# A change to a kernel

A Trainium2 kernel in Tile for eight cores. Each change is traced through the code before it is run; then its result is given, and at the end why.

## The inputs

From the reference program:

~~~python
kernel_name = 'mk_conv_attn_hybrid_d2_conv_nchw512_r4_4c7895'
~~~

The reference program's inputs, by name, type and shape, before any split over the cores:

~~~text
x: bfloat16 [4, 128, 16, 16]
L0_conv_wq: bfloat16 [16, 128]
L0_conv_bq: bfloat16 [16]
L0_conv_wk: bfloat16 [16, 128]
L0_conv_bk: bfloat16 [16]
L0_conv_wv: bfloat16 [128, 128]
L0_conv_bv: bfloat16 [128]
L0_conv_gamma: bfloat16 [1]
L1_attn_Wk: bfloat16 [128, 128]
L1_attn_Wq: bfloat16 [128, 128]
L1_attn_Wv: bfloat16 [128, 128]
L1_ffn_gate_w: bfloat16 [8, 128]
L1_ffn_w1: bfloat16 [8, 512, 128]
L1_ffn_b1: bfloat16 [8, 512]
L1_ffn_w2: bfloat16 [8, 128, 512]
L1_ffn_b2: bfloat16 [8, 128]
~~~

## The kernel

This version passes the check below.

~~~python
import numpy as np
import ml_dtypes
import concourse.bass as bass
import concourse.tile as tile
from concourse import mybir
from concourse.libnrt import (
    PhysicalAddress,
    get_dma_mask_from_physical,
    logical_to_physical_core_id,
)
F32 = mybir.dt.float32
BF = mybir.dt.bfloat16
ACT = mybir.ActivationFunctionType
ALU = mybir.AluOpType
AX = mybir.AxisListType
GROUPS = [list(range(8))]
SHIFT = 0.25
def input_shard_spec():
    img = ("core_a", "core_b")
    return {
        "x": (img, None, None, None),
        "L1_ffn_b1": (("core_a", "core_b", "hbm"), None),
        "L1_ffn_w1": (("core_a", "core_b", "hbm"), None, None),
        "L1_ffn_w2": (("core_a", "core_b", "hbm"), None, None),
    }
def _consts():
    bf = ml_dtypes.bfloat16
    ident = np.eye(128, dtype=np.float32).astype(bf)
    p = np.arange(128)
    wp = (p // 16) % 2
    masks = np.stack([wp == 0, wp == 1], axis=1).astype(np.float32)
    return ident, masks
def kernel(tc: tile.TileContext, ins: dict, outs: list) -> None:
    nc = tc.nc
    out = outs[0]
    ident_np, masks_np = _consts()
    ident_d = nc.inline_tensor(ident_np, name="c_ident")
    masks_d = nc.inline_tensor(masks_np, name="c_masks")
    xd = ins["x"][:, :, :, :].rearrange("b c h w -> (b c) (h w)")
    mm = nc.tensor.matmul
    E_ = mybir.EngineType
    with (
        tc.sbuf_pool(name="sb", bufs=1) as sb,
        tc.sbuf_pool(name="wk2", bufs=2) as sb2,
        tc.sbuf_pool(name="wk4", bufs=4) as sb4,
        tc.psum_pool(name="pa", bufs=4) as pa,
        tc.psum_pool(name="pb", bufs=2) as pb,
        tc.psum_pool(name="pc", bufs=1) as pc,
        tc.psum_pool(name="pd", bufs=1) as pd,
        tc.manual_schedule(engines={E_.PE, E_.DVE, E_.Activation, E_.Pool, E_.SP}),
    ):
        def T_(shape, dt, name):
            return sb.tile(shape, dt, name=name)
        wq = T_([16, 128], BF, "wq")
        wk = T_([16, 128], BF, "wk")
        bq = T_([16, 1], BF, "bq")
        x = T_([128, 256], BF, "x")
        ident = T_([128, 128], BF, "ident")
        hp_mask = T_([128, 2], F32, "hp_mask")
        w1n = T_([128, 4, 128], BF, "w1n")
        w2n = T_([128, 512], BF, "w2n")
        wvn = T_([128, 128], BF, "wvn")
        bvz = T_([128, 128], BF, "bvz")
        gam = T_([128, 1], BF, "gam")
        Wq = T_([128, 128], BF, "Wq")
        Wk = T_([128, 128], BF, "Wk")
        Wv = T_([128, 128], BF, "Wv")
        gwn = T_([8, 128], BF, "gwn")
        b1 = T_([1, 512], BF, "b1")
        b1s = T_([1, 128], BF, "b1s")
        cen = T_([128, 128], BF, "cen")
        w1t = T_([128, 512], BF, "w1t")
        ident2 = T_([128, 128, 2], BF, "ident2")
        b2 = T_([128, 128], BF, "b2")
        combb = T_([128, 128], BF, "combb")
        ones = T_([128, 128], BF, "ones")
        eps = T_([128, 1], F32, "eps")
        wT = T_([128, 1024], BF, "wT")
        wall = T_([128, 8, 1024], BF, "wall")
        G = T_([128, 8, 128], BF, "G")
        va = T_([128, 2, 8, 17], BF, "va")
        xt1 = T_([128, 128], BF, "xt1")
        xt1o = T_([128, 128], BF, "xt1o")
        warm_n = [0]
        def warm(n, cols=512, pool=None, tag="d", tail=0):
            if not n:
                return
            warm_n[0] += 1
            w = (pool or pd).tile([128, 512], F32, name=f"warm{warm_n[0]}", tag=tag)
            for c in [cols] * n + [tail] * (tail > 0):
                mm(
                    w[:, 0:c],
                    lhsT=ones[:],
                    rhs=ones[:].unsqueeze(1).broadcast_to([128, 4, 128])[:, 0 : c // 128],
                    start=True,
                    stop=True,
                )
        nc.sync.dma_start(out=wq[:], in_=ins["L0_conv_wq"][:, :])
        nc.scalar.dma_start(out=wk[:], in_=ins["L0_conv_wk"][:, :])
        nc.gpsimd.dma_start(out=bq[:], in_=ins["L0_conv_bq"][:].unsqueeze(1))
        nc.sync.dma_start(out=x[:], in_=xd)
        nc.scalar.preload_act_table_set("natural_log_exp_and_others")
        nc.scalar.dma_start(out=ident[:], in_=ident_d[:, :])
        nc.sync.dma_start(out=wvn[:], in_=ins["L0_conv_wv"][:, :])
        nc.scalar.dma_start(out=w2n[:], in_=ins["L1_ffn_w2"][0, :, :])
        nc.sync.dma_start(out=w1n[:], in_=ins["L1_ffn_w1"][0, :, :].rearrange("(k p) d -> p k d", p=128))
        nc.vector.memset(ones[:], 1.0)
        nc.vector.memset(bvz[:], 0.0)
        nc.vector.memset(b1s[:], 1.0 / (128 * SHIFT))
        nc.vector.memset(eps[:], 1e-5)
        nc.vector.memset(b2[:], 0.0)
        nc.vector.memset(combb[:], 0.0)
        half = nc.vector.partition_id() % 2
        nc.gpsimd.dma_start(out=bvz[0:1, :], in_=ins["L0_conv_bv"][:].unsqueeze(0))
        nc.gpsimd.dma_start(out=gam[:], in_=ins["L0_conv_gamma"][:].unsqueeze(0).broadcast_to([128, 1]))
        nc.gpsimd.dma_start(out=hp_mask[:], in_=masks_d[:, :])
        nc.sync.dma_start(out=b1[:], in_=ins["L1_ffn_b1"][:, :])
        nc.sync.dma_start(out=Wk[:], in_=ins["L1_attn_Wk"][:, :])
        nc.sync.dma_start(out=Wq[:], in_=ins["L1_attn_Wq"][:, :])
        nc.sync.dma_start(out=Wv[:], in_=ins["L1_attn_Wv"][:, :])
        nc.sync.dma_start(out=gwn[:], in_=ins["L1_ffn_gate_w"][:, :])
        nc.sync.dma_start(out=b2[0:8, :], in_=ins["L1_ffn_b2"][:, :])
        warm(4, tail=384)
        m_ps = pa.tile([128, 256], F32, name="m_ps", tag="a")
        mm(m_ps[:, 0:128], lhsT=wq[:], rhs=wk[:], start=True, stop=True)
        M = T_([128, 128], BF, "M")
        nc.vector.tensor_copy(M[:], m_ps[:, 0:128])
        u_ps = pa.tile([128, 1], F32, name="u_ps", tag="a")
        mm(u_ps[:], lhsT=wk[:], rhs=bq[:], start=True, stop=True)
        u = T_([128, 1], F32, "u")
        nc.scalar.copy(u[:], u_ps[:])
        warm(1)
        v_ps = pb.tile([128, 4, 128], F32, name="v_ps", tag="b")
        q_ps = pa.tile([128, 16, 2, 8], F32, name="q_ps", tag="a")
        mm(q_ps[:], lhsT=M[:], rhs=x[:].rearrange("c (h p w) -> c h p w", h=16, p=2), start=True, stop=True)
        qs = T_([128, 4, 2, 16], BF, "qs")
        nc.vector.tensor_scalar(
            qs[:].rearrange("c w a h -> c h a w"),
            q_ps[:, :, bass.ds(half, 1), :].rearrange("c h o (a w) -> c h (o a) w", a=2),
            u[:, 0:1],
            None,
            op0=ALU.add,
        )
        t_ps = pd.tile([128, 128], BF, name="t_ps", tag="d")
        wvT = T_([128, 128], BF, "wvT")
        mm(v_ps[:], lhsT=ones[:], rhs=bvz[:].unsqueeze(1).broadcast_to([128, 4, 128]), start=True, stop=True, skip_group_check=True)
        nc.tensor.transpose(t_ps[:], wvn[:], ident[:])
        nc.scalar.copy(wvT[:], t_ps[:])
        exch = tc.collective(replica_groups=GROUPS, shared_outs=[xt1o[:], wall[:]], sems=2)
        cc1 = exch.__enter__()
        xp = x[:].rearrange("c (h g k) -> c k g h", h=16, g=4)
        xdup = T_([128, 4, 4, 2, 16], BF, "xdup")
        nc.gpsimd.tensor_copy(xdup[:, :, :, 0, :], xp)
        nc.gpsimd.tensor_copy(xdup[:, :, :, 1, :], xp)
        nc.gpsimd.tensor_scalar(cen[:], ident[:], -1.0 / 128, None, op0=ALU.add)
        xlp = T_([128, 2, 16, 4], BF, "xlp")
        nc.vector.tensor_copy(
            xlp[:].rearrange("c a v w -> c a w v"),
            x[:, bass.ds(half * 128, 128)].rearrange("c (a w v) -> c a w v", a=2, w=4),
        )
        A = T_([128, 4, 16, 4], BF, "A")
        E = pa.tile([128, 4, 16, 4], F32, name="E", tag="a")
        mg = T_([128, 2], F32, "mg")
        VT = T_([128, 2, 4, 128], BF, "VT")
        nc.vector.tensor_tensor(mg[:], hp_mask[:], gam[:].broadcast_to([128, 2]), op=ALU.mult)
        for kg in range(4):
            for wi in range(4):
                mm(
                    E[kg * 32 : kg * 32 + 32, :, :, wi],
                    lhsT=qs[:, wi].rearrange("c a h -> c (a h)"),
                    rhs=x[:, kg * 64 : kg * 64 + 64],
                    start=(wi == 0),
                    stop=True,
                    tile_position=(0, kg * 32),
                    skip_group_check=True,
                )
        mx = T_([128, 4, 4], BF, "mx")
        nc.vector.tensor_reduce(mx[:], E[:].rearrange("p k v w -> p k w v"), axis=AX.X, op=ALU.max, negate=True)
        def emit_v(ki):
            mm(
                v_ps[:, ki, :],
                lhsT=xdup[:, ki].rearrange("c g p h -> c (g p h)"),
                rhs=wvT[:],
                start=False,
                stop=True,
                skip_group_check=True,
            )
        for ki in range(4):
            emit_v(ki)
        mm(
            E[:],
            lhsT=ident[:],
            rhs=mx[:].unsqueeze(2).broadcast_to([128, 4, 16, 4]),
            start=False,
            stop=True,
            skip_group_check=True,
        )
        ex = T_([128, 4, 16, 4], BF, "ex")
        nc.scalar.activation(ex[:], E[:], ACT.Exp)
        sm = T_([128, 4, 4], F32, "sm")
        rc = T_([128, 4, 4], BF, "rc")
        nc.vector.tensor_reduce(sm[:], ex[:].rearrange("p k v w -> p k w v"), axis=AX.X, op=ALU.add)
        nc.scalar.activation(VT[:, 0], v_ps[:], ACT.Copy, scale=mg[:, 0:1])
        with nc.allow_low_precision(reason="softmax normaliser"):
            nc.vector.reciprocal(rc[:], sm[:])
        nc.scalar.activation(VT[:, 1], v_ps[:], ACT.Copy, scale=mg[:, 1:2])
        nc.vector.tensor_tensor(A[:], ex[:], rc[:].unsqueeze(2).broadcast_to([128, 4, 16, 4]), op=ALU.mult)
        TO = pc.tile([128, 512], F32, name="TO", tag="c")
        T = TO[:, 0:128]
        O01 = TO[:, 256:324].rearrange("n (h d) -> n h d", h=4)
        mm(T, lhsT=xlp[:].rearrange("c a v w -> c (a v w)"), rhs=ident[:], start=True, stop=True, skip_group_check=True)
        w1t_ps = pa.tile([128, 512], BF, name="w1t_ps", tag="a")
        w2t_ps = pb.tile([128, 512], BF, name="w2t_ps", tag="b")
        for k in range(4):
            nc.tensor.transpose(w1t_ps[:, k * 128 : k * 128 + 128], w1n[:, k, :], ident[:])
        warm(1)
        for k in range(4):
            nc.tensor.transpose(w2t_ps[:, k * 128 : k * 128 + 128], w2n[:, k * 128 : k * 128 + 128], ident[:])
        nc.scalar.copy(w1t[:], w1t_ps[:])
        for wh in range(2):
            for ki in range(4):
                mm(
                    TO[64 * wh : 64 * wh + 64, 0:128],
                    lhsT=A[:, ki].rearrange("p v w -> p (v w)"),
                    rhs=VT[:, wh, ki, :],
                    start=False,
                    stop=True,
                    tile_position=(0, 64 * wh),
                    skip_group_check=True,
                )
        w1c_ps = pb.tile([128, 512], F32, name="w1c_ps", tag="b")
        mm(w1c_ps[:], lhsT=cen[:], rhs=w1t[:], start=True, stop=True, skip_group_check=True)
        mm(w1c_ps[:], lhsT=b1s[:], rhs=b1[:], start=False, stop=True, skip_group_check=True)
        nc.gpsimd.memset(va[:], 1.0)
        nc.gpsimd.tensor_copy(ident2[:], ident[:].unsqueeze(2).broadcast_to([128, 128, 2]))
        nc.gpsimd.memset(G[:], 0.0)
        def ln_stats(src, n, name):
            st = T_([128, n, 6], F32, name + "_st")
            mv = T_([128, n, 2], F32, name + "_mv")
            for j in range(n):
                nc.vector.bn_stats(st[:, j, :], src[j])
            for j in range(n):
                nc.vector.bn_aggr(mv[:, j, :], st[:, j, :])
            return mv, ln_rstd(mv, n, name)
        def ln_rstd(mv, n, name):
            ln = T_([128, n], F32, name + "_ln")
            rs = T_([128, n], F32, name + "_rs")
            nc.scalar.activation(ln[:], mv[:, :, 1], ACT.Ln, bias=eps[:])
            nc.scalar.activation(rs[:], ln[:], ACT.Exp, scale=-0.5)
            return rs
        def ln_center(dst, src, mv, j):
            nc.vector.tensor_scalar(dst, src, mv[:, j, 0:1], None, op0=ALU.subtract)
        g_ps = pd.tile([128, 8], BF, name="g_ps", tag="d")
        nc.tensor.transpose(g_ps[:], gwn[:], ident[0:8, 0:8])
        warm(2, 512, pa, "a")
        mv1, rs1 = ln_stats([T], 1, "l1")
        xc1 = T_([128, 128], BF, "xc1")
        xn1 = T_([128, 128], BF, "xn1")
        xt1_ps = pd.tile([128, 128], BF, name="xt1_ps", tag="d")
        ln_center(xc1[:], T, mv1, 0)
        gwT = T_([128, 8], BF, "gwT")
        nc.scalar.copy(gwT[:], g_ps[:])
        nc.scalar.copy(wT[:, 0:512], w1c_ps[:])
        nc.vector.tensor_scalar(xn1[:], xc1[:], rs1[:, 0:1], None, op0=ALU.mult)
        nc.tensor.transpose(xt1_ps[:], xn1[:], ident[:])
        warm(1, 256, pa, "a")
        nc.vector.tensor_copy(xt1[:], xt1_ps[:])
        for arm in tc.SwitchCoreId([mybir.EngineType.Pool], n=128):
            me = arm.logical % 8
            a_, b_ = (logical_to_physical_core_id(arm.logical - me + r, arm.node_id_4) for r in (me, me ^ 1))
            dst = PhysicalAddress.from_phys(b_, node_id=arm.node_id_4)
            mask = get_dma_mask_from_physical(a_, b_)
            cc1.remote_dma(
                xt1o[:],
                xt1[:],
                remote_sem=cc1.sems[0],
                pid=dst.pnc,
                routing_id=dst.rid,
                dma_engine_mask=mask,
            )
            cc1.wait_inc(
                cc1.sems[0], bin(get_dma_mask_from_physical(b_, a_)).count("1"), acquire=[xt1o[:]]
            )
        xch = [xt1, xt1o]
        kp = pa.tile([128, 128], F32, name="kp", tag="a")
        mm(kp[:], lhsT=Wk[:], rhs=xt1[:], start=True, stop=True)
        q2 = T_([128, 2, 128], BF, "q2")
        kb = T_([128, 2, 128], BF, "kb")
        def emit_q(j):
            qp = pd.tile([128, 128], F32, name="qp", tag="d")
            mm(qp[:], lhsT=Wq[:], rhs=xch[j][:], start=True, stop=True)
            nc.scalar.copy(q2[:, j], qp[:])
        def emit_va(j):
            vp = pb.tile([128, 128], F32, name="vp", tag="b")
            mm(vp[:], lhsT=xch[j][:], rhs=Wv[:], start=True, stop=True)
            nc.scalar.copy(va[:, j, :, 0:16], vp[:].rearrange("m (h d) -> m h d", h=8))
        emit_q(0)
        nc.vector.tensor_tensor(
            kb[:],
            kp[:].unsqueeze(1).broadcast_to([128, 2, 128]),
            hp_mask[:].unsqueeze(2).broadcast_to([128, 2, 128]),
            op=ALU.mult,
        )
        emit_va(0)
        nc.vector.tensor_copy(wT[:, 512:1024], w2t_ps[:])
        inc = cc1.remote_dma_broadcast_einops(wall[:], wT[:], remote_sem=cc1.sems[1], repeat="R p f -> S p R f")
        cc1.wait_inc(cc1.sems[1], inc, acquire=[wall[:]])
        exch.__exit__(None, None, None)
        S, nm, D, ST, AT = [], [], [], {}, {}
        def emit_S(g, j):
            r = slice(32 * g, 32 * g + 32)
            if j == 0:
                S.append(pa.tile([128, 2, 2, 128], F32, name="S", tag="a"))
            for hp in range(2):
                mm(
                    S[g][:, hp, j],
                    lhsT=kb[r, hp, :],
                    rhs=q2[r, j],
                    start=(j == 0 and hp == 0),
                    stop=True,
                    tile_position=(32 * g, 0),
                    skip_group_check=True,
                )
        nmh = T_([128, 4, 2, 2], F32, "nmh")
        def emit_mx(g, j):
            nc.vector.tensor_reduce(nmh[:, g, j], S[g][:, :, j], axis=AX.X, op=ALU.max, negate=True)
        for g in range(4):
            emit_S(g, 0)
        for g in range(4):
            emit_mx(g, 0)
        def emit_ST(g, mt):
            r = slice(32 * g, 32 * g + 32)
            if mt == 0:
                ST[g] = (pb if g < 2 else pa).tile([128, 2, 2, 128], F32, name="ST", tag="b" if g < 2 else "a")
            mm(
                ST[g][:, mt],
                lhsT=q2[r, mt],
                rhs=kb[r, :, :],
                start=(mt == 0),
                stop=True,
                tile_position=(32 * g, 0),
                skip_group_check=True,
            )
        warm(2)
        emit_q(1)
        for g in range(4):
            emit_S(g, 1)
        emit_va(1)
        for g in range(4):
            n_ = T_([128, 2], F32 if g < 3 else BF, f"nm{g}")
            emit_mx(g, 1)
            nc.vector.tensor_tensor(n_[:], nmh[:, g, 0], nmh[:, g, 1], op=ALU.min)
            if g == 3:
                d_ = T_([128, 128, 2], BF, f"D{g}")
                nc.vector.tensor_tensor(d_[:], ident2[:], n_[:].unsqueeze(1).broadcast_to([128, 128, 2]), op=ALU.mult)
                D.append(d_[:].rearrange("p n h -> p h n"))
            else:
                d_ = T_([128, 2, 128], BF, f"D{g}")
                nc.gpsimd.tensor_tensor(d_[:, 0], ident[:], n_[:, 0:1].broadcast_to([128, 128]), op=ALU.mult)
                if g < 2:
                    nc.scalar.activation(d_[:, 1], ident[:], ACT.Copy, scale=n_[:, 1:2])
                else:
                    nc.vector.tensor_scalar(d_[:, 1], ident[:], n_[:, 1:2], None, op0=ALU.mult)
                D.append(d_[:])
            nm.append(n_)
        def emit_sh(g):
            mm(
                ST[g][:],
                lhsT=ones[:],
                rhs=D[g].unsqueeze(1).broadcast_to([128, 2, 2, 128]),
                start=False,
                stop=True,
                skip_group_check=True,
            )
            at_ = sb2.tile([128, 2, 2, 128], BF, name="AT", tag="AT")
            nc.scalar.activation(at_[:], ST[g][:], ACT.Exp, scale=0.25)
            AT[g] = at_
        def emit_O(g):
            O, h0 = (O01, 0) if g < 2 else (O23[:], 4)
            for hp in range(2):
                for mt in range(2):
                    mm(
                        O[:, 2 * g + hp - h0, :],
                        lhsT=AT[g][:, mt, hp, :],
                        rhs=va[:, mt, 2 * g + hp, :],
                        start=(mt == 0),
                        stop=(mt == 1),
                    )
        rec = T_([128, 8], F32, "rec")
        at = T_([128, 8, 16], F32, "at")
        t2 = T_([128, 128], F32, "t2")
        st2 = T_([128, 2, 6], F32, "st2")
        def emit_t2(i, O, h0, h1):
            cs = slice(16 * h0, 16 * h1)
            nc.vector.reciprocal(rec[:, h0:h1], O[:, :, 16])
            nc.vector.tensor_tensor(
                at[:, h0:h1],
                O[:, :, 0:16],
                rec[:, h0:h1].unsqueeze(2).broadcast_to([128, h1 - h0, 16]),
                op=ALU.mult,
            )
            nc.vector.tensor_tensor(t2[:, cs], at[:, h0:h1].rearrange("n h d -> n (h d)"), T[:, cs], op=ALU.add)
            nc.vector.bn_stats(st2[:, i, :], t2[:, cs])
        for g in range(2):
            for mt in range(2):
                emit_ST(g, mt)
        for mt in range(2):
            emit_ST(2, mt)
        emit_sh(0)
        for mt in range(2):
            emit_ST(3, mt)
        emit_sh(1)
        emit_sh(2)
        emit_O(0)
        emit_sh(3)
        emit_O(1)
        emit_t2(0, O01, 0, 4)
        O23 = pd.tile([128, 4, 17], F32, name="O23", tag="d")
        emit_O(2)
        warm(1, 512, pb, "b")
        emit_O(3)
        emit_t2(1, O23[:], 4, 8)
        warm(7, 512, pb, "b")
        mv2 = T_([128, 1, 2], F32, "mv2")
        nc.vector.bn_aggr(mv2[:, 0, :], st2[:])
        rs2 = ln_rstd(mv2, 1, "l2")
        nc.scalar.preload_act_table(ACT.Gelu)
        xc2 = T_([128, 128], BF, "xc2")
        xn2 = T_([128, 128], BF, "xn2")
        ln_center(xc2[:], t2[:], mv2, 0)
        nc.vector.tensor_scalar(xn2[:], xc2[:], rs2[:, 0:1], None, op0=ALU.mult)
        xt2_ps = pd.tile([128, 128], BF, name="xt2_ps", tag="d")
        nc.tensor.transpose(xt2_ps[:], xn2[:], ident[:])
        xt2 = T_([128, 128], BF, "xt2")
        xs2 = T_([128, 128], BF, "xs2")
        nc.vector.tensor_scalar(xs2[:], xt2_ps[:], SHIFT, None, op0=ALU.add)
        nc.vector.tensor_copy(xt2[:], xt2_ps[:])
        H = {}
        def emit_h(e):
            H[e] = pa.tile([128, 4, 128], F32, name="H", tag="a")
            for k in range(4):
                mm(
                    H[e][:, k, :],
                    lhsT=wall[:, e, k * 128 : k * 128 + 128],
                    rhs=xs2[:],
                    start=True,
                    stop=True,
                    skip_group_check=True,
                )
        hg = {}
        def emit_gelu(e, k0=0, k1=4):
            if e not in hg:
                hg[e] = sb4.tile([128, 4, 128], BF, name="hg", tag="hg")
            nc.scalar.activation(hg[e][:, k0:k1], H[e][:, k0:k1], ACT.Gelu)
        y = {}
        def emit_y(e):
            y[e] = (pd if e % 3 == 2 else pb).tile([128, 128], F32, name="y", tag="d" if e % 3 == 2 else "b")
            for k in range(4):
                mm(
                    y[e][:],
                    lhsT=hg[e][:, k, :],
                    rhs=wall[:, e, 512 + k * 128 : 512 + k * 128 + 128],
                    start=(k == 0),
                    stop=(k == 3),
                )
        acc = [t2, None]
        def emit_acc(e):
            last = e >= 4
            nxt = T_([128, 128], BF if last else F32, f"acc{e}")
            i = e % 2
            if acc[i] is None:
                nc.vector.tensor_scalar(nxt[:], y[e][:], comb[:, e : e + 1], None, op0=ALU.mult)
            else:
                nc.vector.scalar_tensor_tensor(
                    nxt[:], y[e][:], comb[:, e : e + 1], acc[i][:], op0=ALU.mult, op1=ALU.add
                )
            acc[i] = nxt
        emit_h(0)
        gl_ps = pd.tile([128, 8], F32, name="gl_ps", tag="d")
        mm(gl_ps[:], lhsT=xt2[:], rhs=gwT[:], start=True, stop=True)
        emit_gelu(0)
        emit_h(1)
        emit_h(2)
        emit_h(3)
        top = T_([128, 8], F32, "top")
        nc.vector.max(top[:], gl_ps[:])
        dv = T_([128, 1], F32, "dv")
        nc.vector.tensor_tensor(dv[:], top[:, 0:1], top[:, 1:2], op=ALU.subtract)
        th = T_([128, 1], F32, "th")
        nc.scalar.activation(th[:], dv[:], ACT.Tanh, scale=0.5)
        emit_gelu(1)
        hsel = T_([128, 8], F32, "hsel")
        nc.vector.tensor_scalar(hsel[:], gl_ps[:], top[:, 1:2], 0.5, op0=ALU.is_ge, op1=ALU.mult)
        sgn = T_([128, 8], F32, "sgn")
        nc.vector.scalar_tensor_tensor(sgn[:], gl_ps[:], top[:, 0:1], hsel[:], op0=ALU.is_equal, op1=ALU.subtract)
        comb = T_([128, 8], F32, "comb")
        nc.vector.scalar_tensor_tensor(comb[:], sgn[:], th[:, 0:1], hsel[:], op0=ALU.mult, op1=ALU.add)
        nc.gpsimd.tensor_copy(combb[:, 0:8], comb[:])
        c7 = T_([128, 128], BF, "c7")
        nc.gpsimd.tensor_copy(c7[:], comb[:, 7:8].broadcast_to([128, 128]))
        F = pc.tile([128, 512], F32, name="F", tag="c")
        f_ps, cb_ps, ct_ps = F[:, 0:128], F[:, 128:256], F[:, 256:384]
        combT = T_([128, 128], BF, "combT")
        cb = T_([128, 128], BF, "cb")
        hs = T_([128, 4, 128], BF, "hs")
        y6 = T_([128, 128], BF, "y6")
        def emit_hs(k0, k1):
            nc.vector.tensor_tensor(
                hs[:, k0:k1], hg[7][:, k0:k1], cb[:].unsqueeze(1).broadcast_to([128, k1 - k0, 128]), op=ALU.mult
            )
        def emit_f(k0, k1):
            for k in range(k0, k1):
                mm(
                    f_ps,
                    lhsT=wall[:, 7, 512 + k * 128 : 512 + k * 128 + 128],
                    rhs=hs[:, k, :],
                    start=False,
                    stop=True,
                    skip_group_check=True,
                )
        def emit_fT(src):
            mm(f_ps, lhsT=src, rhs=ident[:], start=False, stop=True, skip_group_check=True)
        emit_gelu(2)
        emit_y(0)
        emit_h(4)
        emit_acc(0)
        emit_gelu(3)
        emit_y(1)
        emit_h(5)
        emit_acc(1)
        emit_gelu(4)
        emit_y(2)
        mm(ct_ps, lhsT=combb[:], rhs=ident[:], start=True, stop=True, skip_group_check=True)
        mm(cb_ps, lhsT=c7[:], rhs=ident[:], start=True, stop=True, skip_group_check=True)
        emit_acc(2)
        nc.vector.tensor_copy(combT[:], ct_ps)
        nc.vector.tensor_copy(cb[:], cb_ps)
        emit_h(6)
        emit_gelu(5)
        emit_y(3)
        emit_acc(3)
        emit_h(7)
        emit_gelu(6)
        emit_y(4)
        emit_acc(4)
        emit_gelu(7, 0, 2)
        emit_y(5)
        emit_acc(5)
        mm(f_ps, lhsT=b2[:], rhs=combT[:], start=True, stop=True, skip_group_check=True)
        emit_gelu(7, 2, 4)
        emit_y(6)
        nc.scalar.activation(y6[:], y[6][:], ACT.Copy, scale=comb[:, 6:7])
        emit_hs(0, 2)
        emit_hs(2, 4)
        emit_fT(acc[0][:])
        emit_fT(acc[1][:])
        emit_f(0, 2)
        emit_fT(y6[:])
        emit_f(2, 4)
        fin = T_([128, 128], BF, "fin")
        nc.vector.tensor_copy(
            fin[:].rearrange("d (a w v) -> d a v w", a=2, w=4), f_ps.rearrange("d (a v w) -> d a v w", a=2, v=16)
        )
        with tc.collective(replica_groups=GROUPS, shared_outs=[G[:]], sems=1) as cc:
            for arm in tc.SwitchCoreId([mybir.EngineType.Pool], n=128):
                me = arm.logical % 8
                base = arm.logical - me
                def phys(rank):
                    return logical_to_physical_core_id(base + rank, arm.node_id_4)
                dst = PhysicalAddress.from_phys(phys(0), node_id=arm.node_id_4)
                mask = get_dma_mask_from_physical(phys(me), phys(0))
                for r in range(8):
                    if r == me:
                        cc.remote_dma(
                            G[:, r, :],
                            fin[:],
                            remote_sem=cc.sems[0],
                            pid=dst.pnc,
                            routing_id=dst.rid,
                            dma_engine_mask=mask,
                        )
                if me == 0:
                    total = sum(bin(get_dma_mask_from_physical(phys(r), phys(0))).count("1") for r in range(8))
                    cc.wait_inc(cc.sems[0], total, acquire=[G[:]])
        nc.sync.dma_start(
            out=out[:, :, :, :].rearrange("b c h w -> c b (h w)"),
            in_=G[:].rearrange("c (b s) t -> c b (s t)", b=4),
        )
~~~

## The check

Each version is built for the chip and then run in the instruction-level simulator with its race detector on. The run must end, and the outputs must be finite and agree with the reference within bounds. A version can fail by a data race, a semaphore race, a deadlock, NaN or inf, wrong values, a read of memory that it has not written, or a refusal by the build. The simulator fills memory that was never written with NaN and refuses most reads of bytes that still belong to an earlier tile. Tile gives a tile its slot at its first write; tiles of one tag take their slots in the order in which the code first writes them, while other ready work may be reordered; a deadlock over slots is found when the kernel is built.

## Change 1, to the kernel above

~~~diff
--- before.py
+++ after.py
@@ -95,6 +95,9 @@
                     start=True,
                     stop=True,
                 )
+        def fill(n):
+            for _ in range(n):
+                mm(TO[:, 384:512], lhsT=ones[:], rhs=ones[:], start=True, stop=True, skip_group_check=True)
         nc.sync.dma_start(out=wq[:], in_=ins["L0_conv_wq"][:, :])
         nc.scalar.dma_start(out=wk[:], in_=ins["L0_conv_wk"][:, :])
         nc.gpsimd.dma_start(out=bq[:], in_=ins["L0_conv_bq"][:].unsqueeze(1))
@@ -125,6 +128,9 @@
         mm(m_ps[:, 0:128], lhsT=wq[:], rhs=wk[:], start=True, stop=True)
         M = T_([128, 128], BF, "M")
         nc.vector.tensor_copy(M[:], m_ps[:, 0:128])
+        xp = x[:].rearrange("c (h g k) -> c k g h", h=16, g=4)
+        xdup = T_([128, 4, 4, 2, 16], BF, "xdup")
+        nc.vector.tensor_copy(xdup[:, :, :, 1, :], xp)
         u_ps = pa.tile([128, 1], F32, name="u_ps", tag="a")
         mm(u_ps[:], lhsT=wk[:], rhs=bq[:], start=True, stop=True)
         u = T_([128, 1], F32, "u")
@@ -143,16 +149,15 @@
         )
         t_ps = pd.tile([128, 128], BF, name="t_ps", tag="d")
         wvT = T_([128, 128], BF, "wvT")
+        nc.tensor.transpose(t_ps[:], wvn[:], ident[:])
         mm(v_ps[:], lhsT=ones[:], rhs=bvz[:].unsqueeze(1).broadcast_to([128, 4, 128]), start=True, stop=True, skip_group_check=True)
-        nc.tensor.transpose(t_ps[:], wvn[:], ident[:])
         nc.scalar.copy(wvT[:], t_ps[:])
         exch = tc.collective(replica_groups=GROUPS, shared_outs=[xt1o[:], wall[:]], sems=2)
         cc1 = exch.__enter__()
-        xp = x[:].rearrange("c (h g k) -> c k g h", h=16, g=4)
-        xdup = T_([128, 4, 4, 2, 16], BF, "xdup")
         nc.gpsimd.tensor_copy(xdup[:, :, :, 0, :], xp)
-        nc.gpsimd.tensor_copy(xdup[:, :, :, 1, :], xp)
+        nc.gpsimd.memset(va[:], 1.0)
         nc.gpsimd.tensor_scalar(cen[:], ident[:], -1.0 / 128, None, op0=ALU.add)
+        nc.gpsimd.tensor_copy(ident2[:], ident[:].unsqueeze(2).broadcast_to([128, 128, 2]))
         xlp = T_([128, 2, 16, 4], BF, "xlp")
         nc.vector.tensor_copy(
             xlp[:].rearrange("c a v w -> c a w v"),
@@ -197,10 +202,10 @@
         )
         ex = T_([128, 4, 16, 4], BF, "ex")
         nc.scalar.activation(ex[:], E[:], ACT.Exp)
+        nc.vector.tensor_scalar(VT[:, 0], v_ps[:], mg[:, 0:1], None, op0=ALU.mult)
         sm = T_([128, 4, 4], F32, "sm")
         rc = T_([128, 4, 4], BF, "rc")
         nc.vector.tensor_reduce(sm[:], ex[:].rearrange("p k v w -> p k w v"), axis=AX.X, op=ALU.add)
-        nc.scalar.activation(VT[:, 0], v_ps[:], ACT.Copy, scale=mg[:, 0:1])
         with nc.allow_low_precision(reason="softmax normaliser"):
             nc.vector.reciprocal(rc[:], sm[:])
         nc.scalar.activation(VT[:, 1], v_ps[:], ACT.Copy, scale=mg[:, 1:2])
@@ -217,6 +222,7 @@
         for k in range(4):
             nc.tensor.transpose(w2t_ps[:, k * 128 : k * 128 + 128], w2n[:, k * 128 : k * 128 + 128], ident[:])
         nc.scalar.copy(w1t[:], w1t_ps[:])
+        nc.scalar.copy(wT[:, 512:1024], w2t_ps[:])
         for wh in range(2):
             for ki in range(4):
                 mm(
@@ -231,8 +237,6 @@
         w1c_ps = pb.tile([128, 512], F32, name="w1c_ps", tag="b")
         mm(w1c_ps[:], lhsT=cen[:], rhs=w1t[:], start=True, stop=True, skip_group_check=True)
         mm(w1c_ps[:], lhsT=b1s[:], rhs=b1[:], start=False, stop=True, skip_group_check=True)
-        nc.gpsimd.memset(va[:], 1.0)
-        nc.gpsimd.tensor_copy(ident2[:], ident[:].unsqueeze(2).broadcast_to([128, 128, 2]))
         nc.gpsimd.memset(G[:], 0.0)
         def ln_stats(src, n, name):
             st = T_([128, n, 6], F32, name + "_st")
@@ -252,7 +256,7 @@
             nc.vector.tensor_scalar(dst, src, mv[:, j, 0:1], None, op0=ALU.subtract)
         g_ps = pd.tile([128, 8], BF, name="g_ps", tag="d")
         nc.tensor.transpose(g_ps[:], gwn[:], ident[0:8, 0:8])
-        warm(2, 512, pa, "a")
+        fill(8)
         mv1, rs1 = ln_stats([T], 1, "l1")
         xc1 = T_([128, 128], BF, "xc1")
         xn1 = T_([128, 128], BF, "xn1")
@@ -263,7 +267,7 @@
         nc.scalar.copy(wT[:, 0:512], w1c_ps[:])
         nc.vector.tensor_scalar(xn1[:], xc1[:], rs1[:, 0:1], None, op0=ALU.mult)
         nc.tensor.transpose(xt1_ps[:], xn1[:], ident[:])
-        warm(1, 256, pa, "a")
+        fill(6)
         nc.vector.tensor_copy(xt1[:], xt1_ps[:])
         for arm in tc.SwitchCoreId([mybir.EngineType.Pool], n=128):
             me = arm.logical % 8
@@ -281,6 +285,9 @@
             cc1.wait_inc(
                 cc1.sems[0], bin(get_dma_mask_from_physical(b_, a_)).count("1"), acquire=[xt1o[:]]
             )
+        inc = cc1.remote_dma_broadcast_einops(wall[:], wT[:], remote_sem=cc1.sems[1], repeat="R p f -> S p R f")
+        cc1.wait_inc(cc1.sems[1], inc, acquire=[wall[:]])
+        exch.__exit__(None, None, None)
         xch = [xt1, xt1o]
         kp = pa.tile([128, 128], F32, name="kp", tag="a")
         mm(kp[:], lhsT=Wk[:], rhs=xt1[:], start=True, stop=True)
@@ -302,10 +309,6 @@
             op=ALU.mult,
         )
         emit_va(0)
-        nc.vector.tensor_copy(wT[:, 512:1024], w2t_ps[:])
-        inc = cc1.remote_dma_broadcast_einops(wall[:], wT[:], remote_sem=cc1.sems[1], repeat="R p f -> S p R f")
-        cc1.wait_inc(cc1.sems[1], inc, acquire=[wall[:]])
-        exch.__exit__(None, None, None)
         S, nm, D, ST, AT = [], [], [], {}, {}
         def emit_S(g, j):
             r = slice(32 * g, 32 * g + 32)
@@ -324,6 +327,7 @@
         nmh = T_([128, 4, 2, 2], F32, "nmh")
         def emit_mx(g, j):
             nc.vector.tensor_reduce(nmh[:, g, j], S[g][:, :, j], axis=AX.X, op=ALU.max, negate=True)
+        fill(7)
         for g in range(4):
             emit_S(g, 0)
         for g in range(4):
@@ -341,14 +345,19 @@
                 tile_position=(32 * g, 0),
                 skip_group_check=True,
             )
-        warm(2)
+        fill(2)
         emit_q(1)
+        fill(4)
         for g in range(4):
             emit_S(g, 1)
         emit_va(1)
         for g in range(4):
             n_ = T_([128, 2], F32 if g < 3 else BF, f"nm{g}")
-            emit_mx(g, 1)
+            if g == 0:
+                emit_mx(0, 1)
+                emit_mx(1, 1)
+            elif g < 3:
+                emit_mx(g + 1, 1)
             nc.vector.tensor_tensor(n_[:], nmh[:, g, 0], nmh[:, g, 1], op=ALU.min)
             if g == 3:
                 d_ = T_([128, 128, 2], BF, f"D{g}")
~~~

### Trace

1. Hunks in order.
- `fill(n)` is defined: matmuls into `TO[:, 384:512]`, pool `pc`, tag "c", `start=True`.
- The `xp`/`xdup` definitions move up, and half 1 of `xdup` moves from Pool to DVE.
- The `wvn` transpose and the bias matmul into `v_ps` swap.
- `va` memset and the `ident2` copy move up on Pool.
- `VT[:, 0]` moves from ACT to DVE, ahead of `sm`.
- The copy `w2t_ps` to `wT[:, 512:1024]` moves from DVE to ACT, and earlier.
- `warm` calls on tags "a" and "d" become `fill(8)`, `fill(6)`, `fill(2)`; `fill(7)` and `fill(4)` are added.
- The `wall` broadcast, its wait and `exch.__exit__` move ahead of `kp`.
- The second-half `emit_mx` calls are issued one group ahead.

2. Names in `fill`. It is defined long before `TO`. `TO` is a local of `kernel`, resolved at the call. The first call, `fill(8)`, comes after `TO = pc.tile([128, 512], F32, ...)` and after the first write `mm(T, ...)`. `ones` is [128,128] BF and is memset early. The output is 128 fp32 columns, bytes 1536 to 2048 of the one 2 KiB bank. It is in bounds and legal. Columns 384 to 511 of `TO` are read by no printed line.

3. Can `start=True` in `fill` destroy a sum in the same bank? The Trainium skill's PSUM page says such a matmul clears the written-bits of the whole bank in the touched quadrants, while the data stays. An open accumulation would therefore be lost. `T` opens with `mm(T, ..., start=True)` and receives eight matmuls with `start=False` over `wh` 0..1 and `ki` 0..3. All are on PE ahead of `fill(8)`. After that, `T` is only read: `bn_stats`, `ln_center`, and later `op=ALU.add` in `emit_t2`. `O01` opens each (g, hp) pair with `start=(mt == 0)` and follows at once with mt = 1. Its first trip, `emit_O(0)`, comes after the last `fill(4)`. No fill lies between a pair. Matmuls complete in program order, so no partial sum is open when a fill runs, and `T` keeps its data.

4. Does a fill collide with DVE reading the bank? That would be a bank conflict even though the columns differ.
- `fill(8)` is written before `ln_stats([T], ...)`. Tile orders any pair from two engines on one bank within a tensor, so `bn_stats` waits for the eighth fill.
- `fill(6)` comes after `ln_center(xc1[:], T, ...)`, and the transpose of `xn1` just before it on PE already depends on that read through `xc1`.
- `fill(7)`, `fill(2)` and `fill(4)` have no new DVE reader before `emit_t2(0, ...)`, which reads `O01` and `T` after `emit_O`.

All accesses go through the single tile `TO`, so the bank-level tracking applies. The cost is time only.

5. Row tiles. Two PE writes into one bank and quadrant from different row tiles of one tiling mode would not be protected by queue order. The writes to `TO` use `tile_position=(0, 64 * wh)` and full-array matmuls, so the row offset is always 0. The row-tiled `S` and `ST` matmuls go to tags "a" and "b", which are other banks.

6. `xdup`. The DVE copy writes `xdup[:, :, :, 1, :]` with shape [128,4,4,16], and `xp` has the order c k g h, also 4,4,16. `x` was loaded by `nc.sync.dma_start(out=x[:], ...)` above. Pool writes index 0 of the same axis, so the bytes are disjoint. `emit_v` reads both halves through tile dependencies. The old Pool half-1 write is gone, and nothing else fed that half.

7. Transpose and bias swap. `t_ps` is in `pd` and `v_ps` in `pb`, so they are different banks; the transpose clears only its own. The bias matmul still opens all of `v_ps` before `emit_v` accumulates with `start=False`. `t_ps` takes the "d" slot after the warm tile, in the same order as before.

8. Pool moves. `va` gets 1.0 before the ACT writes `va[:, j, :, 0:16]`, so column 16 stays 1.0. `ident2` needs `ident`, whose DMA is issued earlier. `cen` sits between them and is needed by `w1c_ps`; Pool has no wait on PE ahead of it.

9. `VT[:, 0]` on DVE. It has one PSUM tensor input, `v_ps`, an fp32 [128,1] scalar `mg[:, 0:1]`, and bf16 output to SBUF, which is legal. `mg` is written earlier on DVE, with tile dependencies. ACT reads `v_ps` for `VT[:, 1]` in the same bank. These are two engines in one tensor, so Tile serialises them. Order cycle? DVE's `VT[:, 0]` waits only on PE `emit_v`, which is ahead of the E update on PE and needs `wvT`, `xdup` and the bias. None of those comes from a later DVE instruction.

10. `wT[:, 512:1024]` on ACT. PE transposes into `w2t_ps` before this copy. Tag "b" has two slots: `v_ps` and `w2t_ps` hold them, then `w1c_ps` takes `v_ps`'s after both `VT` reads. ACT waits for the transposes, and these depend on `w2n`, `ident` and the slot only. `vp` then finds a slot once ACT has drained `w1c_ps` or `w2t_ps`. No cycle appears.

11. Tags "a" and "d" after the warms go. Tag "a" sees fewer tiles. `kp` takes one slot until `kb` is written, and `S[3]` may need that slot; `kb` depends on `kp` and `hp_mask` only. Tag "d": `g_ps`, `xt1_ps`, `qp` 0, `qp` 1 follow one another. `g_ps` is drained by `gwT` on ACT, after `rs1` and before the transpose of `xn1` must write; `rs1` needs only DVE statistics. This also closes.

12. Exchange moved up. Is `wT` complete at the send? `nc.scalar.copy(wT[:, 0:512], w1c_ps[:])` and the new ACT copy are both above it, so the broadcast depends on both. Pool order remains `xt1` send, wait on `sems[0]`, broadcast, wait on `sems[1]`. Semaphores are distinct and counts unchanged. The lines previously before the exit (`kp`, `emit_q(0)`, `emit_va(0)`) are PE, ACT and DVE work on local `xt1`. `xt1o` is first read by `emit_q(1)`, after the exit in both versions and after its acquire. Internals of the exit are not printed.

13. `emit_mx(g, 1)` by hand: g=0 does groups 0 and 1; g=1 does 2; g=2 does 3; g=3 does none. Each `nmh[:, g, 1]` is written before its `min`: group 3 at g=2, read at g=3. `S` slots release for `ST[2]` and `ST[3]` after these reductions, which need only `emit_S(g, 1)`, earlier on PE. At g=2 DVE's `emit_mx(3, 1)` waits on nothing later.

14. Weighing. No fault was found. The riskiest new access is the `start=True` fill in the bank of `T` and `O01`. It closes because the last `start=False` matmul into `T` precedes `fill(8)`, and `emit_O` opens its groups after the last fill. Bank order against DVE rests on the single tile `TO`. The remaining doubt is the unseen collective exit. The forecast is a pass.

Verdict before the run: it passes the check (chance of passing: 88 in 100).

### Result

The version passed the check.

## Why change 1 passed

A near version was refused by the build:

~~~text
AssertionError: matmul: the stationary operand (lhsT) lowers to [[256, 128], [4, 4], [0, 2], [16, 16]], which must be a [K, M] pattern with exactly one free dimension (got 4 dims including the partition dim); slice or rearrange lhsT so its free dims merge (the compiler back end: "RHS AP can only have one free dimension")
~~~

From that version to this one:

~~~diff
--- before.py
+++ after.py
@@ -129,4 +129,7 @@
         M = T_([128, 128], BF, "M")
         nc.vector.tensor_copy(M[:], m_ps[:, 0:128])
+        xp = x[:].rearrange("c (h g k) -> c k g h", h=16, g=4)
+        xdup = T_([128, 4, 4, 2, 16], BF, "xdup")
+        nc.vector.tensor_copy(xdup[:, :, :, 1, :], xp)
         u_ps = pa.tile([128, 1], F32, name="u_ps", tag="a")
         mm(u_ps[:], lhsT=wk[:], rhs=bq[:], start=True, stop=True)
@@ -152,5 +155,5 @@
         exch = tc.collective(replica_groups=GROUPS, shared_outs=[xt1o[:], wall[:]], sems=2)
         cc1 = exch.__enter__()
-        xk = x[:].rearrange("c (h g k) -> c k g h", h=16, g=4)
+        nc.gpsimd.tensor_copy(xdup[:, :, :, 0, :], xp)
         nc.gpsimd.memset(va[:], 1.0)
         nc.gpsimd.tensor_scalar(cen[:], ident[:], -1.0 / 128, None, op0=ALU.add)
@@ -182,5 +185,5 @@
             mm(
                 v_ps[:, ki, :],
-                lhsT=xk[:, ki].unsqueeze(2).broadcast_to([128, 4, 2, 16]),
+                lhsT=xdup[:, ki].rearrange("c g p h -> c (g p h)"),
                 rhs=wvT[:],
                 start=False,
@@ -200,13 +203,11 @@
         ex = T_([128, 4, 16, 4], BF, "ex")
         nc.scalar.activation(ex[:], E[:], ACT.Exp)
+        nc.vector.tensor_scalar(VT[:, 0], v_ps[:], mg[:, 0:1], None, op0=ALU.mult)
         sm = T_([128, 4, 4], F32, "sm")
         rc = T_([128, 4, 4], BF, "rc")
         nc.vector.tensor_reduce(sm[:], ex[:].rearrange("p k v w -> p k w v"), axis=AX.X, op=ALU.add)
-        nc.scalar.activation(VT[:, 0], v_ps[:], ACT.Copy, scale=mg[:, 0:1])
         with nc.allow_low_precision(reason="softmax normaliser"):
             nc.vector.reciprocal(rc[:], sm[:])
-        nc.gpsimd.tensor_tensor(
-            VT[:, 1], v_ps[:], mg[:, 1:2].unsqueeze(2).broadcast_to([128, 4, 128]), op=ALU.mult
-        )
+        nc.scalar.activation(VT[:, 1], v_ps[:], ACT.Copy, scale=mg[:, 1:2])
         nc.vector.tensor_tensor(A[:], ex[:], rc[:].unsqueeze(2).broadcast_to([128, 4, 16, 4]), op=ALU.mult)
         TO = pc.tile([128, 512], F32, name="TO", tag="c")
@@ -222,5 +223,5 @@
             nc.tensor.transpose(w2t_ps[:, k * 128 : k * 128 + 128], w2n[:, k * 128 : k * 128 + 128], ident[:])
         nc.scalar.copy(w1t[:], w1t_ps[:])
-        nc.gpsimd.tensor_copy(wT[:, 512:1024], w2t_ps[:])
+        nc.scalar.copy(wT[:, 512:1024], w2t_ps[:])
         for wh in range(2):
             for ki in range(4):
@@ -309,4 +310,5 @@
         )
         emit_va(0)
+        S, nm, D, ST, AT = [], [], [], {}, {}
         def emit_S(g, j):
             r = slice(32 * g, 32 * g + 32)
~~~

The easiest place to break was the build of the stationary operand of `emit_v`, whose writers this change splits over two engines. The line that keeps it legal is `lhsT=xdup[:, ki].rearrange("c g p h -> c (g p h)")`. `xdup` is a real tile of shape `[128, 4, 4, 2, 16]`. A slice at one `ki` has steps 32, 16 and 1 for g, p and h, so 4 × 2 × 16 merges into one free run of 128 elements.

The near version built no copy and passed `xk[:, ki].unsqueeze(2).broadcast_to([128, 4, 2, 16])`. The message prints its lowering: step 4 count 4, step 0 count 2, step 16 count 16. Those steps cannot merge, and the builder demands exactly one free dimension for lhsT. That rule comes from the message. The same diff also moves two reads of PSUM off Pool, which cannot access PSUM (`VT[:, 1]` from `v_ps` and `wT[:, 512:1024]` from `w2t_ps`), moves `VT[:, 0]` from ACT to DVE, and adds the line `S, nm, D, ST, AT = [], [], [], {}, {}`; the message reports none of these.

In this version DVE writes `xdup[:, :, :, 1, :]` and Pool writes `xdup[:, :, :, 0, :]`. These are disjoint bytes, both written from `xp` before `emit_v`, and Tile orders the reads behind them.

Another new hazard, `fill` with `start=True` in the bank of `T`, is harmless: the eight `start=False` matmuls into `T` precede it, and no `emit_O` pair is open.

On a chip. No chip run of this version is shown, and a pass in the simulator leaves that open.

The trace in hindsight. The forecast was right. Step 6 covered the writers of `xdup`, and step 3 covered the `fill` bank; both hold. Step 6 did not test the merged lhsT pattern, which is where the near version fell.

Step 12 is false in "Pool order remains `xt1` send, wait on `sems[0]`, broadcast, wait on `sems[1]`". By default `wait_inc` executes nothing and holds no engine. It makes this core's later accesses of `xt1o` and `wall` wait for the count.

Step 12 left the collective exit to unprinted code. The passing run settles that doubt for the simulator. The recounts of steps 3, 11 and 13 hold: eight matmuls into `T`, five tiles (`kp` and four `S`) over four slots, and every `nmh` half written before its `min`.

To carry over. When a change rebuilds or moves the copy behind a matmul's lhsT, compute the operand's steps and confirm they merge into one free dimension, and that every half is written before the read; a broadcast view whose step 0 stands beside another free dimension does not replace the copy.
